# A change to a kernel

A Trainium2 kernel in raw Bass. Each change is traced through the code before it is run; then its result is given, and at the end why.

## The inputs

From the reference program:

~~~python
kernel_name = 'mk_perceiver_d1_seqx_r2_d00bf1'
~~~

The reference program's inputs, by name, type and shape:

~~~text
x: float32 [1, 512, 512]
ctx_1024: float32 [1, 8192, 512]
L0_xattn_Wq: float32 [512, 512]
L0_xattn_bq: float32 [512]
L0_xattn_Wk: float32 [512, 512]
L0_xattn_bk: float32 [512]
L0_xattn_Wv: float32 [512, 512]
L0_xattn_bv: float32 [512]
L0_xattn_Wo: float32 [512, 512]
L0_xattn_bo: float32 [512]
L0_attn_W_Q: float32 [512, 512]
L0_attn_W_K: float32 [512, 512]
L0_attn_W_V: float32 [512, 512]
L0_attn_W_O: float32 [512, 512]
L0_attn_q_ln_w: float32 [32]
L0_attn_q_ln_b: float32 [32]
L0_attn_k_ln_w: float32 [32]
L0_attn_k_ln_b: float32 [32]
L0_attn_sparse_W_V: float32 [16, 32, 128]
L0_attn_sparse_W_O: float32 [16, 128, 32]
L0_ffn_Wg: float32 [512, 8]
L0_ffn_W1: float32 [8, 512, 1024]
L0_ffn_b1: float32 [8, 1024]
L0_ffn_W2: float32 [8, 1024, 512]
L0_ffn_b2: float32 [8, 512]
~~~

## The kernel

This version passes the check below. Parts that the changes do not touch are left out, as marked.

~~~python
from contextlib import ExitStack
import concourse.bass as bass
from concourse import mybir
F32 = mybir.dt.float32
F32R = mybir.dt.float32r
BF16 = mybir.dt.bfloat16
U32 = mybir.dt.uint32
ALU = mybir.AluOpType
ACT = mybir.ActivationFunctionType
AX = mybir.AxisListType
P = 128
D = 512
DC = D // P
N = 512
NT = N // P
# ... lines 16 to 18 left out
KT = CH // P
H = 16
HD = D // H
HG = P // HD
G = H // HG
SCALE = HD ** -0.5
# ... lines 25 to 27 left out
E = 8
FF = 1024
FC = FF // P
NEG = -3.0e38
STK = 3 * HD
# ... lines 33 to 35 left out
RING = 3
BLOCKS = NCH // 2
PER_BLOCK = G * NT * 2
ITEMS = ([("k", 0), ("k", 1)]
# ... lines 40 to 47 left out
def allocators(nc, stack, tag):
    def sb(name, shape, dt=F32):
        return stack.enter_context(nc.sbuf_tensor(f"{tag}_{name}", shape, dt))
    def pb(name, shape, dt=F32):
        return stack.enter_context(nc.psum_tensor(f"{tag}_{name}", shape, dt))
    def sem(name):
        return stack.enter_context(nc.semaphore(f"{tag}_{name}"))
    return sb, pb, sem
# ... lines 56 to 60 left out
        mm = pe.matmul(out, left, right, start=(n == 0), stop=(n == 3 * len(a) - 1))
# ... lines 62 to 78 left out
def prepare(nc, c):
    c.spent = []
    with ExitStack() as stack:
        sb, pb, _ = allocators(nc, stack, "prep")
        def sem(name):
            c.spent.append(nc.alloc_semaphore(name=f"prep_{name}"))
# ... lines 85 to 91 left out
        hT = sb("hT", [P, DC, N])
        tp = [pb(f"tp{i}", [P, N]) for i in range(2)]
        qp = [pb(f"qp{i}", [P, N]) for i in range(2)]
        x_in, wq_in, wk_in, wv_in, small_in = (sem(n) for n in ("x_in", "wq_in", "wk_in", "wv_in", "small_in"))
        s_const, s_ident = sem("const"), sem("ident")
        s_stats, s_var, s_std, s_rstd, s_h = sem("stats"), sem("var"), sem("std"), sem("rstd"), sem("h")
        s_tp, s_hT, s_q, s_qT, s_qhi, s_qlo, s_whi, s_wlo = (
            sem(n) for n in ("tp", "hT", "q", "qT", "qhi", "qlo", "whi", "wlo"))
# ... lines 100 to 114 left out
        def _(pool):
            pool.memset(c.ident[:, :], 0.0).then_inc(s_ident, 1)
            pool.wait_ge(s_ident, 1)
            pool.affine_select(out=c.ident[:, :], in_=c.ident[:, :], compare_op=ALU.not_equal, fill=1.0,
# ... lines 119 to 126 left out
        def _(act):
# ... lines 128 to 131 left out
            for k in range(DC):
                act.wait_ge(s_tp, k + 1)
                act.activation(hT[:, k, :], tp[k % 2][:, :], ACT.Copy).then_inc(s_hT, 1)
            act.wait_ge(wk_in, 16)
            act.activation(c.wk_hi[:, :, :], w_raw["wk"][:, :, :], ACT.Copy).then_inc(s_whi, 1)
            act.wait_ge(small_in, 48)
            for g in range(G):
                act.wait_ge(s_q, g + 1)
                act.activation(h[:, g, :], qp[g % 2][:, :], ACT.Identity, bias=c.bq[:, g:g + 1]).then_inc(s_qT, 1)
                if g == 0:
                    act.wait_ge(wv_in, 16)
                    act.activation(c.wv_hi[:, :, :], w_raw["wv"][:, :, :], ACT.Copy).then_inc(s_whi, 1)
# ... lines 144 to 162 left out
        def _(pe):
            pe.wait_ge(s_ident, 2)
            pe.wait_ge(s_h, NT)
            for k in range(DC):
                if k >= 2:
                    pe.wait_ge(s_hT, k - 1)
                for t in range(NT):
                    mm = pe.transpose(tp[k % 2][:, t * P:(t + 1) * P], h[:, t, k * P:(k + 1) * P], c.ident[:, :])
# ... lines 171 to 188 left out
def layer_norm(dve, x, h, stats, mv, std, rstd, s_stats, s_var, s_std, s_rstd, s_h):
# ... lines 190 to 199 left out
    for t in range(NT):
        dve.tensor_scalar(h[:, t, :], x[:, t, :], mv[:, t, 0:1], rstd[:, t:t + 1],
                          ALU.subtract, ALU.mult).then_inc(s_h, 1)
def project_context(nc, c):
    STEPS = BLOCKS * PER_BLOCK
    FIRST = KT + 1
    WHOLE = 3 * DC
    WIDE, NARROW = WHOLE // 2, WHOLE // 3
    CUT = (WHOLE * (len(ITEMS) * KT - FIRST) - NARROW * (STEPS - 1)) // (WIDE - NARROW)
    ABS = 3
    kinds = [kind for kind, _ in ITEMS for _ in range(4)]
    def count(kind, o):
        return kinds[:o].count(kind)
    def begun(i):
        return WIDE * min(i, CUT) + NARROW * max(i - CUT, 0)
    def pieces(i):
        at, end = begun(i), min(begun(i + 1), WHOLE * (len(ITEMS) * KT - FIRST))
        while at < end:
            stop = min(end, at - at % WHOLE + WHOLE)
            yield FIRST + at // WHOLE, at % WHOLE, at % WHOLE + stop - at
            at = stop
    def finished(i):
        return [o for o, _, end in pieces(i - 1) if end == WHOLE] if i else []
    with ExitStack() as stack:
        sb, pb, _ = allocators(nc, stack, "ctx")
        used = []
        def sem(name):
            used.append(nc.alloc_semaphore(name=f"ctx_{name}"))
# ... lines 228 to 234 left out
        dif = pb("dif", [P, 2 * CH])
        tot = [pb(f"tot{i}", [P, 2 * CH]) for i in range(2)]
# ... lines 237 to 248 left out
        def _(sp):
# ... lines 250 to 252 left out
            def queries(half):
                for place_, part in ((0, f32(c.q_hi[:, :, :])), (1, f32(c.q_hi[:, :, :])), (2, c.q_lo)):
                    for j in range(HG):
                        heads = slice(H // 2 * half + j, H // 2 * half + H // 2, HG)
                        sp.dma_start(f32(c.stacks[HD * place_:HD * place_ + HD, heads, :]),
                                     part[HD * j:HD * j + HD, 2 * half:2 * half + 2, :]).then_inc(s_stack, 16)
            load(2)
            for o in range(4 * len(ITEMS)):
                kind, n = ITEMS[o // 4]
                at = o % 4
                if o % 4 == 2 and o // 4 + 3 < len(ITEMS):
                    load(o // 4 + 3)
                if at % 2 == 0 or n == 0 and kind == "k":
                    continue
                w, two = at // 2, slice(at - 1, at + 1)
                if kind == "k":
# ... lines 269 to 272 left out
                if at == 3 and o // 4 >= len(ITEMS) - RING and o // 4 < len(ITEMS) - 1:
# ... lines 274 to 295 left out
        def _(pe):
            def project(o, begin, end):
                kind, n = ITEMS[o // 4]
                b, at, out = o // 4 % RING, o % 4, proj[o % 2][:, :]
                if begin == 0:
                    if at == 0:
# ... lines 302 to 307 left out
                cols = slice(at * P, at * P + P)
                if kind == "k":
# ... lines 310 to 317 left out
            def scores(i, out, keys, done):
                m, g, t, half = place(i)
                for r in range(2):
                    rows = slice(HD * (2 * half + r), HD * (2 * half + r) + HD)
# ... lines 322 to 328 left out
            for i in range(STEPS):
                if i + 1 < STEPS:
# ... lines 331 to 339 left out
                if i + 1 < STEPS:
# ... lines 341 to 345 left out
        def _(act):
            def evacuate(o):
                kind, n = ITEMS[o // 4]
                at, bank = o % 4, proj[o % 2][:, :]
                act.wait_ge(s_out, o + 1)
                if kind == "k":
                    if n >= 2:
                        act.wait_ge(k_hi_out[n % 2][at // 2], 16 * (n // 2))
                        if n < 4:
                            act.wait_ge(s_pair0, 2 * at + 2)
                        else:
                            act.wait_ge(s_pair, 2 * (n // 2 - 1))
                    act.activation(k_hi[n % 2][:, at, :], bank, ACT.Identity, bias=c.bk[:, at:at + 1]).then_inc(k_hi_done, 1)
                else:
                    if n >= 1:
                        act.wait_ge(v_out[at // 2], 16 * n)
                    act.activation(v[:, :, at, :], bank.rearrange("p (g d) -> p g d", g=G), ACT.Copy).then_inc(v_done, 1)
            for o in range(4, FIRST):
                evacuate(o)
            for i in range(STEPS):
# ... lines 366 to 372 left out
        def _(dve):
            def low(o):
                kind, n = ITEMS[o // 4]
                at = o % 4
                if kind == "k":
                    if n >= 1:
                        dve.wait_ge(k_lo_out[at // 2], 16 * n)
                    dve.wait_ge(k_hi_done, count("k", o + 1))
                    dve.scalar_tensor_tensor(out=k_lo[:, at, :], in0=proj[o % 2][:, :], scalar=c.bk[:, at:at + 1],
                                             in1=f32(k_hi[n % 2][:, at, :]), op0=ALU.add, op1=ALU.subtract).then_inc(k_lo_done, 1)
                    if n == 1:
                        even, odd = f32(k_hi[0][:, at, :]), f32(k_hi[1][:, at, :])
                        dve.tensor_tensor(k_dif[0][:, at, :], even, odd, ALU.subtract).then_inc(s_pair0, 1)
                        dve.tensor_tensor(k_sum[0][:, at, :], even, odd, ALU.add).then_inc(s_pair0, 1)
            for o in range(4, FIRST):
                low(o)
            for i in range(STEPS):
# ... lines 390 to 392 left out
                for r in range(2):
                    at = (HG * g + 2 * half + r) * NT + t
                    dve.tensor_tensor_reduce(out=size[:, i % ABS, r * CH:(r + 1) * CH], in0=tot[i % 2][:, r * CH:(r + 1) * CH],
                                             in1=size[:, i % ABS, r * CH:(r + 1) * CH], scale=0.5, scalar=NEG,
                                             op0=ALU.add, op1=ALU.max, accum_out=best[:, at, m:m + 1]).then_inc(s_max, 1)
                for o in finished(i):
                    low(o)
            dve.wait_ge(s_max, 2 * STEPS)
            dve.tensor_reduce(c.neg[:, :, :].rearrange("p h t -> p (h t)"), best[:, :, :], AX.X, ALU.max).then_inc(s_best, 1)
            dve.wait_ge(s_best, 1)
def stack_copies(engine, stacks, part, place, s_copy):
    for j in range(HG):
        src, dst = part[HD * j:HD * j + HD, :, :], stacks[HD * place:HD * place + HD, j::HG, :]
        if engine.engine == mybir.EngineType.SP:
            engine.dma_start(f32(dst), src).then_inc(s_copy, 16)
        elif engine.engine == mybir.EngineType.Activation:
            engine.activation(dst, src, ACT.Copy).then_inc(s_copy, 1)
        else:
            engine.tensor_copy(dst, src).then_inc(s_copy, 1)
def attend_context(nc, c):
    CHUNKS = 3
    PER_G = NCH * KT
    TILES = G * PER_G
    SLOTS = 6
# ... lines 417 to 426 left out
    with ExitStack() as stack:
        sb, pb, sem = allocators(nc, stack, "att")
        kst = [sb(f"kst{b}", [STK + 2, HG, CH], F32R) for b in range(CHUNKS)]
        val = [sb(f"val{b}", [P, KT, P]) for b in range(CHUNKS)]
        pr = sb("pr", [P, SLOTS, HG, N])
        tot = [sb(f"tot{b}", [P, HG, N]) for b in range(2)]
        rs = sb("rs", [P, N])
        whole = sb("whole", [P, N])
        sc = [pb(f"sc{s}", [P, 2 * N]) for s in range(PAIRS)]
        o, den = pb("o", [P, N]), pb("den", [P, N])
# ... lines 437 to 440 left out
        s_rs, s_norm, s_out = sem("rs"), sem("norm"), sem("out")
# ... lines 442 to 447 left out
        xh = pr[:, (TILES - 2) % SLOTS - 2, :, :]
        banks = [sc[(2 * TILES - n) % PAIRS][:, half * N:(half + 1) * N] for n in (3, 2, 1) for half in range(2)]
        acc, tp = banks[0:NT], banks[NT:] + [o[:, :], den[:, :]]
        s_bo, bo_in = sem("bo"), sem("bo_in")
        s_mm, s_x, s_stats, s_rstd, s_var, s_std, s_h, s_tp, s_hT = (
            sem(n) for n in ("mm", "x", "stats", "rstd", "var", "std", "h", "tp", "hT"))
        block = stack.enter_context(nc.Block())
        s_shift, s_turned = sem("shift"), sem("turned")
        shift = c.yT[:, 0, :].rearrange("p (t w) -> p t w", w=P)
        stage, s_stage = c.yT[:, 1, :], sem("stage")
        parts = shift.rearrange("p t (j w) -> p j t w", w=HD)
        def turn(pe, out):
            for t in range(NT):
                mm = pe.transpose(out[:, t * P:(t + 1) * P], shift[:, t, :], c.ident[:, :])
            mm.then_inc(s_turned, 1)
        def take_row(engine, h, bank, done):
            j = h % HG
            src, dst = bank[HD * j:HD * j + 2, 0:N], c.stacks[MROW:MROW + 2, h, :]
            if engine.engine == mybir.EngineType.Activation:
                engine.activation(dst, src, ACT.Copy).then_inc(done, 1)
            else:
                engine.tensor_copy(dst, src).then_inc(done, 1)
        def weigh(engine, g):
            engine.tensor_tensor(c.aoT[:, g, :], whole[:, :], rs[:, :], ALU.mult).then_inc(s_norm, 1)
            engine.wait_ge(s_norm, g + 1)
            engine.tensor_scalar(c.aoT[:, g, :], c.aoT[:, g, :], c.bv[:, g:g + 1], None, ALU.add).then_inc(s_out, 1)
# ... lines 474 to 493 left out
        def _(sp):
            for m in range(G * NCH):
# ... lines 496 to 498 left out
                for row, part in ((0, 0), (1, 1), (2, 0)):
                    sp.dma_start(f32(kst[b][HD * row:HD * row + HD, :, :]),
                                 c.k_dram[chunk, g, part].rearrange("(j d) k -> d j k", j=HG)).then_inc(k_in[b], 16)
# ... lines 502 to 515 left out
        def _(pe):
# ... lines 517 to 521 left out
            def scores(pair):
                T, s = divmod(pair, 2)
                m, at = T // KT, T % KT * P
# ... lines 525 to 530 left out
                for r in range(2):
                    j = 2 * s + r
                    mm = pe.matmul(sc[pair % PAIRS][:, r * N:(r + 1) * N], kst[m % CHUNKS][:, j, at:at + P],
                                   c.stacks[0:STK + 2, HG * (T // PER_G) + j, :], start=True, stop=True)
                mm.then_inc(s_sc, 1)
            def weighted(T):
# ... lines 537 to 542 left out
                for j in range(HG):
                    at = slice(HD * j, HD * j + HD)
                    mm = pe.matmul(o[at, :], val[m % CHUNKS][:, T % KT, at], pr[:, T % SLOTS, j, :],
                                   start=first, stop=False, skip_group_check=True)
                mm.then_inc(s_pv, 1)
            def sums(b):
# ... lines 549 to 555 left out
                for j in range(HG):
                    mm = pe.matmul(den[HD * j:HD * j + HD, :], c.ones[:, :], tot[b % 2][:, j, :],
# ... lines 558 to 588 left out
            for t in range(NT):
                pe.wait_ge(s_h, t + 1)
                for k in range(DC):
                    mm = pe.transpose(tp[t][:, k * P:(k + 1) * P], xh[:, t, k * P:(k + 1) * P], c.ident[:, :])
                mm.then_inc(s_tp, 1)
        @block.scalar
        def _(act):
# ... lines 596 to 598 left out
            for T in range(TILES):
# ... lines 600 to 602 left out
                for s in range(2):
                    act.wait_ge(s_sc, 2 * T + s + 1)
                    act.activation(pr[:, T % SLOTS, 2 * s:2 * s + 2, :],
                                   sc[(2 * T + s) % PAIRS][:, :].rearrange("p (j q) -> p j q", j=2), ACT.Exp,
                                   scale=SCALE).then_inc(s_exp, 1)
            def turned_rows(t):
                act.wait_ge(s_tp, t + 1)
                act.activation(c.hT[:, :, t * P:(t + 1) * P], tp[t].rearrange("p (k q) -> p k q", k=DC),
                               ACT.Copy).then_inc(s_hT, 1)
# ... lines 612 to 619 left out
        def _(dve):
            def shifts(g):
                heads = slice(HG * g, HG * g + HG)
                dve.wait_ge(s_turned, g)
                dve.tensor_copy(parts[:, :, :, 0], f32(shift_hi[:, heads, :])).then_inc(s_shift, 1)
                dve.scalar_tensor_tensor(out=parts[:, :, :, 1], in0=c.neg[:, heads, :], scalar=-1.0, in1=f32(shift_hi[:, heads, :]),
                                         op0=ALU.mult, op1=ALU.subtract).then_inc(s_shift, 1)
            dve.memset(shift, 0.0).then_inc(s_shift, 1)
            dve.tensor_scalar(shift_hi[:, :, :], c.neg[:, :, :], -1.0, None, ALU.mult).then_inc(s_shift, 1)
# ... lines 629 to 633 left out
            def add(T):
# ... lines 635 to 639 left out
                if v == 1:
                    if b >= 2:
                        dve.wait_ge(s_sum, b - 1)
                    so_far = pr[:, (T - 1) % SLOTS, :, :]
# ... lines 644 to 646 left out
                dve.tensor_tensor(tot[b % 2][:, :, :], so_far, pr[:, T % SLOTS, :, :], ALU.add).then_inc(s_add, 1)
            def invert(g):
# ... lines 649 to 651 left out
                dve.reciprocal(rs[:, :], den[:, :]).then_inc(s_rs, 1)
# ... lines 653 to 683 left out
            def normalised(t):
# ... lines 685 to 687 left out
                dve.tensor_scalar(xh[:, t, :], c.x[:, t, :], mv[:, t, 0:1], rstd[:, t:t + 1],
                                  ALU.subtract, ALU.mult).then_inc(s_h, 1)
# ... lines 690 to 709 left out
def load_mixing(sp, c, s_mm):
    wv, wo = mixing_parts(c)
    for j in range(HG):
        sp.dma_start(wv[HD * j:HD * j + HD, :, :], c.dram["spVT"]).then_inc(c.mix_in, 16)
    sp.wait_ge(s_mm, NT)
    for i in range(2):
        part = c.dram["spOT"][:, HD // 2 * i:HD // 2 * i + HD // 2, :]
        for j in range(2 * HG):
            sp.dma_start(wo[i][H * j:H * j + H, :, :], part).then_inc(c.mix_in, 16)
# ... lines 719 to 722 left out
def load_affine(sp, c):
    for j in range(HG):
        sp.dma_start(c.aff[HD * j:HD * j + HD, :], c.dram["affine"]).then_inc(c.aff_in, 16)
def key_rows(engine, c, part, place, groups, done):
    for j in range(HG):
        src, dst = part[HD * j:HD * j + HD, groups, :], c.skst[HD * place:HD * place + HD, j::HG, :][:, groups, :]
        engine.dma_start(f32(dst), src).then_inc(done, 16)
def self_projections(nc, c):
    TILES = 2 * NT
    with ExitStack() as stack:
        sb, pb, sem = allocators(nc, stack, "sp")
# ... lines 734 to 742 left out
        raw = [pb(f"raw{n}", [P, D]) for n in range(TILES)]
        s_raw, s_total, s_mean, s_cen, s_sq, s_spread, s_var, s_std, s_rstd, s_nrm, s_tp, s_full, s_hi, s_lo, s_v, s_scaled = (
            sem(n) for n in ("raw", "total", "mean", "cen", "sq", "spread", "var", "std", "rstd", "nrm", "tp", "full", "hi",
# ... lines 746 to 749 left out
        def heads(ap):
            return ap.rearrange("p (h d) -> p h d", d=HD)
        def wide(ap):
            return ap.unsqueeze(2).broadcast_to([P, H, HD])
# ... lines 754 to 763 left out
        def _(pe):
# ... lines 765 to 769 left out
            def turn(n):
                pe.wait_ge(s_nrm, n + 1)
                for g in range(G):
                    mm = pe.transpose(raw[n][:, g * P:(g + 1) * P], cen[:, n % 3, g * P:(g + 1) * P], c.ident[:, :])
# ... lines 774 to 795 left out
        def _(dve):
            def spreads(n):
# ... lines 798 to 802 left out
                dve.tensor_scalar(std[:, n % 2, :], spread[:, n % 2, :], 1.0 / HD, EPS, ALU.mult, ALU.add).then_inc(s_var, 1)
            def centre(n):
# ... lines 805 to 807 left out
                dve.tensor_scalar(mean[:, n % 2, :], total[:, n, :], 1.0 / HD, None, ALU.mult).then_inc(s_mean, 1)
# ... lines 809 to 811 left out
                dve.tensor_tensor(heads(cen[:, n % 3, :]), heads(raw[n][:, :]), wide(mean[:, n % 2, :]),
                                  ALU.subtract).then_inc(s_cen, 1)
            def scale(n):
                dve.wait_ge(s_std, n + 1)
                dve.reciprocal(rstd[:, n % 2, :], std[:, n % 2, :]).then_inc(s_rstd, 1)
                dve.wait_ge(s_rstd, n + 1)
                dve.tensor_tensor(heads(cen[:, n % 3, :]), heads(cen[:, n % 3, :]), wide(rstd[:, n % 2, :]),
                                  ALU.mult).then_inc(s_nrm, 1)
            def low(n):
                kind, t = divmod(n, NT)
                at = slice(t * P, t * P + P)
                dve.wait_ge(s_hi, n + 1)
                dve.wait_ge(s_full, n + 1)
                dve.tensor_tensor(lo[kind][:, :, at], full[:, n % 2, :, :], f32(hi[kind][:, :, at]), ALU.subtract).then_inc(s_lo, 1)
            centre(0)
            for n in range(1, TILES):
                spreads(n - 1)
                centre(n)
                scale(n - 1)
                if n >= 3:
                    low(n - 3)
            spreads(TILES - 1)
            scale(TILES - 1)
            for n in range(TILES - 3, TILES):
                low(n)
            dve.wait_ge(s_lo, TILES)
        @block.scalar
        def _(act):
            def root(n):
                act.wait_ge(s_var, n + 1)
                act.activation(std[:, n % 2, :], std[:, n % 2, :], ACT.Sqrt).then_inc(s_std, 1)
            def square(n):
                if n >= 1:
                    act.wait_ge(s_spread, n)
                act.wait_ge(s_cen, n + 1)
                act.activation(sq[:, :], cen[:, n % 3, :], ACT.Square).then_inc(s_sq, 1)
            def affine(n):
                kind, t = divmod(n, NT)
                col = 2 * kind
                act.wait_ge(s_tp, n + 1)
                src = raw[n][:, :].rearrange("p (g q) -> p g q", g=G)
                act.activation(hi[kind][:, :, t * P:t * P + P], src, ACT.Identity,
                               scale=c.aff[:, col:col + 1], bias=c.aff[:, col + 1:col + 2]).then_inc(s_hi, 1)
                if n >= 2:
                    act.wait_ge(s_lo, n - 1)
                act.activation(full[:, n % 2, :, :], src, ACT.Identity,
                               scale=c.aff[:, col:col + 1], bias=c.aff[:, col + 1:col + 2]).then_inc(s_full, 1)
            act.wait_ge(c.aff_in, 16 * HG)
            act.activation(c.aff[:, 0:2], c.aff[:, 0:2], ACT.Copy, scale=SCALE).then_inc(s_scaled, 1)
            act.wait_ge(s_scaled, 1)
            for n in range(TILES):
                if n:
                    root(n - 1)
                square(n)
                if n >= 2:
                    affine(n - 2)
            root(TILES - 1)
            affine(TILES - 2)
            act.wait_ge(s_v, 1)
            act.activation(c.sval[:, 0, :], raw[0][:, :], ACT.Copy).then_inc(s_val, 1)
            affine(TILES - 1)
            act.wait_ge(s_hi, TILES)
            key_rows(act, c, f32(hi[1][:, :, :]), 2, slice(0, 1), c.s_copy[0])
            for t in range(1, NT):
                act.wait_ge(s_v, t + 1)
                act.activation(c.sval[:, t, :], raw[t][:, :], ACT.Copy).then_inc(s_val, 1)
            act.wait_ge(s_val, NT)
        @block.gpsimd
        def _(pool):
            pool.wait_ge(s_lo, TILES)
            key_rows(pool, c, f32(lo[1]), 1, slice(0, 1), c.s_copy[2])
# ... lines 883 to 890 stand in the diff
        pr = [c.swqT[:, :, :], c.swkT[:, :, :]]
        den = sb("den", [P, G, STEPS])
        inv = sb("inv", [P, G, STEPS])
        vm = sb("vm", [P, H])
# ... lines 895 to 907 stand in the diff
        block = stack.enter_context(nc.Block())
        SPOTS = HG * HG
        SHORT = N // H
        def place(i):
            g, r = divmod(i, STEPS)
            return g, r // HG, r % HG
        def spot(g, n):
# ... lines 915 to 928 stand in the diff
                key_rows(sp, c, part, at, slice(1, G), c.s_copy[1])
        @block.tensor
        def _(pe):
            def whole(i):
                g, t, j = place(i)
                if i >= FULL:
                    pe.wait_ge(s_exp, i - FULL + 1)
                if i == STEPS:
                    pe.wait_ge(c.s_copy[1], 16 * HG * 3)
                pe.matmul(full[i % FULL][:, :], c.stacks[0:STK, HG * g + j, t * P:(t + 1) * P], c.skst[0:STK, HG * g + j, :],
# ... lines 939 to 967 stand in the diff
            for i in range(FULL - 1):
                whole(i)
            for i in range(ALL):
# ... lines 971 to 982 stand in the diff
                act.wait_ge(s_tp, i + 1)
# ... lines 984 to 995 stand in the diff
                if i >= KEPT:
                    act.wait_ge(s_tp, i - KEPT + 1)
                act.activation(prob[:, i % KEPT, :], full[i % FULL][:, :], ACT.Exp, bias=c.neg[:, HG * g + j, t:t + 1],
# ... lines 999 to 1010 stand in the diff
        def _(pool):
            wv, wo = mixing_parts(c)
            pool.memset(c.mix_bv[:, :], 0.0).then_inc(s_bv, 1)
            pool.wait_ge(c.mix_in, 16 * 5 * HG)
            done = add_up(pool, om[:, 0:HD // 2], wo[0], room, s_om, 0)
            pool.wait_ge(s_om, done)
            done = add_up(pool, om[:, HD // 2:], wo[1], room, s_om, done)
            pool.wait_ge(s_om, done)
            done = add_up(pool, vm[:, :], wv, room, s_om, done)
            pool.wait_ge(s_om, done)
            pool.tensor_scalar(om[:, :], om[:, :], 1.0 / TOPM, None, ALU.mult).then_inc(s_om, 1)
            pool.wait_ge(s_om, done + 1)
            pool.wait_ge(s_bv, 1)
            for j in range(HG):
                rows_ = slice(HD * j, HD * j + HD)
                pool.tensor_scalar(c.mix_bv[rows_, H * j:H * j + H], vm[rows_, :], 1.0 / TOPM, None, ALU.mult).then_inc(s_bv, 1)
                pool.wait_ge(s_bv, 2 + j)
            bo = c.mix_bo
            for half in range(2):
                rows_ = slice(64 * half, 64 * half + 64)
                pool.tensor_copy(bo[rows_, :, :], om[rows_, :].unsqueeze(1).broadcast_to([64, HG, HD])).then_inc(s_bo, 1)
                pool.wait_ge(s_bo, 3 * half + 1)
                pool.affine_select(out=bo[rows_, :, :], in_=bo[rows_, :, :], compare_op=ALU.is_ge, fill=0.0, base=0,
                                   pattern=[[-H, HG], [0, HD]], channel_multiplier=1).then_inc(s_bo, 1)
                pool.wait_ge(s_bo, 3 * half + 2)
                pool.affine_select(out=bo[rows_, :, :], in_=bo[rows_, :, :], compare_op=ALU.is_ge, fill=0.0, base=H - 1,
                                   pattern=[[H, HG], [0, HD]], channel_multiplier=-1).then_inc(s_bo, 1)
# ... lines 1038 to 1050 stand in the diff
        def _(dve):
            def highest(i):
                g, t, j = place(i)
                dve.wait_ge(s_full, i + 1)
                dve.tensor_reduce(c.neg[:, HG * g + j, t:t + 1], full[i % FULL][:, :], AX.X, ALU.max, negate=True).then_inc(s_max, 1)
            def move(i):
                dve.wait_ge(s_tp, i + 1)
# ... lines 1058 to 1064 stand in the diff
                dve.wait_ge(s_inv, g + 1)
                if g >= 2:
                    dve.wait_ge(s_rs, g - 1)
                dve.tensor_copy(wide[:, g % 2, :].rearrange("p (n d) -> p n d", d=HD),
# ... lines 1069 to 1092 stand in the diff
    with ExitStack() as stack:
        sb, pb, sem = allocators(nc, stack, "mix")
        flat = c.hT
        blank = sb("blank", [P, D])
        z = sb("z", [P, 2, N])
        left = sb("left", [P, 2, N])
        best = sb("best", [P, 2, 8])
        zs = sb("zs", [P, 2, N])
        stats = sb("stats", [P, NT, 6])
        mv = sb("mv", [P, NT, 2])
        std = sb("std", [P, NT])
        rstd = sb("rstd", [P, NT])
        zp = [pb(f"zp{i}", [P, N]) for i in range(2)]
        yp = [pb(f"yp{i}", [P, N]) for i in range(2)]
        acc = pb("acc", [P, NT, D])
        tp = [bank[:, :].rearrange("p (k q) -> p k q", k=DC) for bank in (*zp, *yp)]
        s_zp, s_z, s_zs, s_y, s_yT, s_round, s_blank, s_wiped = (
            sem(n) for n in ("zp", "z", "zs", "y", "yT", "round", "blank", "wiped"))
        s_mm, s_stats, s_var, s_std, s_rstd, s_x, s_h, s_tp, s_hT = (
            sem(n) for n in ("mm", "stats", "var", "std", "rstd", "x", "h", "tp", "hT"))
        iota = sb("iota", [P, E])
        edges = sb("edges", [P, 3, E])
        shifted = sb("shifted", [P, E])
        below = sb("below", [P, E, 3, E])
        earlier = sb("earlier", [P, P])
        every = sb("every", [P, P])
        big = sb("big", [P, NT])
        ex = sb("ex", [P, NT, E])
        su = sb("su", [P, NT])
        ri = sb("ri", [P, NT])
        prob = sb("prob", [P, NT, E])
        top = sb("top", [P, NT, 8])
        idx = sb("idx", [P, NT, 8], U32)
        idf = sb("idf", [P, NT, 8])
        pick = sb("pick", [P, 2, NT, E])
        mask = sb("mask", [P, NT, E])
        score = sb("score", [P, NT, E])
        two = sb("two", [P, NT])
        rt = sb("rt", [P, NT])
        more = sb("more", [P, 3, E])
        extra = sb("extra", [P, E])
        reach = sb("reach", [P, E, 3, E])
        ahead = sb("ahead", [P, E])
        move = sb("move", [P, E])
        late = sb("late", [P, NT, E])
        place = sb("place", [P, NT, E])
        spots = sb("spots", [P, 2, NT, E])
        mine = sb("mine", [P, NT, E])
        lg = acc[:, :, 0:E]
        rank = zp[0][:, 0:(NT + 1) * E].rearrange("p (t e) -> p t e", t=NT + 1)
        count = rank[:, NT, :]
        turned = yp[0]
        s_lg, s_step, s_exp, s_set, s_mask, s_rank, s_score, s_turned, s_scT = (
            sem(n) for n in ("lg", "step", "exp", "set", "mask", "rank", "score", "turned", "scT"))
        s_sub, s_slot = sem("sub"), sem("slot")
        block = stack.enter_context(nc.Block())
        @block.sync
        def _(sp):
            sp.dma_start(c.wg[:, :, :], c.dram["Wg"].rearrange("(k p) e -> p k e", p=P)).then_inc(c.gate_in, 16)
            sp.dma_start(c.b2[:, :], c.dram["b2"]).then_inc(c.gate_in, 16)
            sp.dma_start(c.b1[:, :, :], c.dram["b1"]).then_inc(c.gate_in, 16)
            for e in range(AHEAD):
                sp.dma_start(c.w1[e][:, :, :], c.dram["W1"][e].rearrange("(k p) f -> p k f", p=P)).then_inc(c.in1[e], 16)
                if e < 2:
                    sp.dma_start(c.w2[e][:, :, :], c.dram["W2"][e].rearrange("(k p) d -> p k d", p=P)).then_inc(c.in2[e], 16)
            sp.wait_ge(s_blank, 1)
            sp.dma_start(c.rows_dram.rearrange("(n p) d -> p n d", p=P),
                         blank[:, :].unsqueeze(1).broadcast_to([P, E + SPILL, D])).then_inc(s_wiped, 16)
# ... lines 1161 to 1165 left out
        def _(pe):
# ... lines 1167 to 1169 left out
            for t in range(NT):
                pe.matmul(acc[:, t, :], c.ident[:, :], c.x[:, t, :], start=True, stop=False, skip_group_check=True)
# ... lines 1172 to 1188 left out
            def turn(t):
                pe.wait_ge(s_h, t + 1)
                for k in range(DC):
                    mm = pe.transpose(tp[t][:, k, :], c.h[:, t, k * P:(k + 1) * P], c.ident[:, :])
# ... lines 1193 to 1213 left out
            for t in range(NT):
                mm = pe.transpose(turned[0:E, t * P:(t + 1) * P], score[:, t, :], c.ident[:, :])
            mm.then_inc(s_turned, 1)
        @block.scalar
        def _(act):
            for i in range(2):
                act.wait_ge(s_zp, 2 * i + 2)
                act.activation(z[:, i, :], zp[i][:, :], ACT.Copy).then_inc(s_z, 1)
            for b in range(G):
                act.wait_ge(s_y, b + 1)
                act.activation(c.yT[:, b, :], yp[b % 2][:, :], ACT.Copy).then_inc(s_yT, 1)
            def turned_rows(t):
                act.wait_ge(s_tp, t + 1)
                act.activation(c.hT[:, :, t * P:(t + 1) * P], tp[t], ACT.Copy).then_inc(s_hT, 1)
            for t in range(NT):
                act.wait_ge(s_stats, 2 * t + 1)
                act.activation(c.x[:, t, :], acc[:, t, :], ACT.Copy).then_inc(s_x, 1)
# ... lines 1231 to 1238 left out
            act.activation(c.scT[:, :], turned[0:E, :], ACT.Copy).then_inc(s_scT, 1)
            act.wait_ge(s_scT, 1)
        @block.vector
        def _(dve):
# ... lines 1243 to 1262 left out
            def keep(i):
                dve.wait_ge(s_round, struck[i])
                dve.scalar_tensor_tensor(out=zs[:, i, :], in0=left[:, i, :], scalar=NEG, in1=z[:, i, :],
                                         op0=ALU.is_equal, op1=ALU.mult).then_inc(s_zs, 1)
# ... lines 1267 to 1288 left out
            def normalised(t):
# ... lines 1290 to 1293 left out
                dve.tensor_scalar(c.h[:, t, :], c.x[:, t, :], mv[:, t, 0:1], rstd[:, t:t + 1],
                                  ALU.subtract, ALU.mult).then_inc(s_h, 1)
# ... lines 1296 to 1308 left out
            def wide(ap):
# ... lines 1310 to 1318 left out
            dve.tensor_tensor(ex[:, :, :], lg[:, :, :], wide(big[:, :]), ALU.subtract).then_inc(s_sub, 1)
# ... lines 1320 to 1322 left out
            step(dve.tensor_tensor(prob[:, :, :], ex[:, :, :], wide(ri[:, :]), ALU.mult))
            tops = [go(dve.max(out=top[:, t, :], in_=prob[:, t, :])) for t in range(NT)]
            for t in range(NT):
                dve.wait_ge(s_step, tops[t])
                indexed = go(dve.max_index(out=idx[:, t, :], in_max=top[:, t, :], in_values=prob[:, t, :]))
# ... lines 1328 to 1338 left out
            go(dve.tensor_tensor(c.share[:, :, :], pairs(top), rt[:, :].unsqueeze(1).broadcast_to([P, 2, NT]), ALU.mult))
            dve.wait_ge(s_mask, 1)
            step(dve.tensor_tensor(mine[:, :, :], prob[:, :, :], mask[:, :, :], ALU.mult))
            dve.tensor_tensor(score[:, :, :], mine[:, :, :], wide(rt[:, :]), ALU.mult).then_inc(s_score, 1)
            dve.wait_ge(s_rank, 1)
            step(dve.tensor_tensor(more[:, :, :], count.unsqueeze(1).broadcast_to([P, 3, E]), edges[:, :, :], ALU.is_gt))
            reached = go(dve.tensor_tensor(reach[:, :, :, :], more[:, :, :].unsqueeze(1).broadcast_to([P, E, 3, E]),
                                           below[:, :, :, :], ALU.mult))
# ... lines 1347 to 1349 left out
            placed = go(dve.scalar_tensor_tensor(out=place[:, :, :], in0=tall(iota[:, :]), scalar=128.0, in1=rank[:, 0:NT, :],
                                                 op0=ALU.mult, op1=ALU.add))
            dve.wait_ge(s_step, led)
            moved = go(dve.scalar_tensor_tensor(out=move[:, :], in0=ahead[:, :], scalar=128.0, in1=shifted[:, :],
                                                op0=ALU.mult, op1=ALU.add))
# ... lines 1355 to 1357 left out
            step(dve.scalar_tensor_tensor(out=late[:, :, :], in0=rank[:, 0:NT, :], scalar=128.0, in1=tall(move[:, :]),
                                          op0=ALU.is_ge, op1=ALU.mult))
            dve.wait_ge(s_step, placed)
            step(dve.tensor_tensor(place[:, :, :], place[:, :, :], late[:, :, :], ALU.add))
            step(dve.tensor_tensor(spots[:, :, :, :], pick[:, :, :, :], both(place[:, :, :]), ALU.mult))
# ... lines 1363 to 1386 left out
def experts(nc, c):
    TILES = E + SPILL
    KEPT = TILES - 2
    with ExitStack() as stack:
        sb, pb, sem = allocators(nc, stack, "ex")
# ... lines 1392 to 1403 left out
        hp = [pb(f"hp{i}", [P, FC, P]) for i in range(2)]
        yp = [pb(f"yp{i}", [P, D]) for i in range(2)]
        tx = pb("tx", [P, DC, P])
        spare = pb("spare", [P, D])
# ... lines 1408 to 1411 left out
        own, *part = [c.aoT[:, n, :].rearrange("p (t q) -> p t q", q=P) for n in range(3)]
# ... lines 1413 to 1417 left out
        s_own, s_bias, s_plus, s_step, s_part, s_turn, s_back, s_last, s_full = (
            sem(n) for n in ("own", "bias", "plus", "step", "part", "turn", "back", "last", "full"))
# ... lines 1420 to 1459 left out
        def _(pool):
# ... lines 1461 to 1464 left out
            for b in range(2):
                pool.wait_ge(y_out[b], 16 * ((KEPT + 1 - b) // 2))
# ... lines 1467 to 1476 left out
        def _(pe):
            def turn_rows(tau):
# ... lines 1479 to 1481 left out
                for k in range(DC):
                    mm = pe.transpose(tx[:, k, :], xin[tau % XIN][:, k * P:(k + 1) * P], c.ident[:, :])
# ... lines 1484 to 1496 left out
            def turn_shares(n):
# ... lines 1498 to 1501 left out
                for t in range(NT):
                    mm = pe.transpose(tx[:, t, :], part[n][:, t, :], c.ident[:, :])
                mm.then_inc(s_turn, 1)
            def join(n):
                tau = KEPT + n
# ... lines 1507 to 1559 left out
        def _(act):
            for tau in range(TILES):
# ... lines 1562 to 1569 left out
                for f in range(FC):
                    half, at = divmod(f, FC // 2)
                    if at == 0:
                        act.wait_ge(s_hp, 2 * tau + half + 1)
                    act.activation(hid[tau % 2][:, f, :], hp[tau % 2][:, f, :], ACT.Relu, bias=b1[:, f, :]).then_inc(s_hid, 1)
                if tau + 1 < TILES:
# ... lines 1576 to 1578 left out
                    for q in range(4):
                        fs = slice(QUARTER * q, QUARTER * q + QUARTER)
                        act.activation(w2_hi[:, fs, :], w2[tau % 2][:, fs, :], ACT.Copy).then_inc(s_hid, 1)
        @block.vector
        def _(dve):
# ... lines 1584 to 1612 left out
            def shares(n):
                step(dve.tensor_scalar(off[:, :, :], c.where[:, :, :], float(P * (KEPT + n)), None, ALU.subtract))
                for t in range(NT):
                    step(dve.tensor_scalar(part[n][:, t, :], c.number[:, :], off[:, 0, t:t + 1], c.share[:, 0, t:t + 1],
                                           ALU.is_equal, ALU.mult))
                    step(dve.tensor_scalar(own[:, t, :], c.number[:, :], off[:, 1, t:t + 1], c.share[:, 1, t:t + 1],
                                           ALU.is_equal, ALU.mult))
                    step(dve.tensor_tensor(part[n][:, t, :], part[n][:, t, :], own[:, t, :], ALU.add))
                dve.sem_inc(s_part, 1)
# ... lines 1622 to 1647 left out
            for tau in range(TILES):
# ... lines 1649 to 1660 left out
                if tau in (2, 3):
                    shares(tau - 2)
            for t in range(NT):
                dve.wait_ge(g_in[t], 32)
                for k in range(2):
# ... lines 1666 to 1669 left out
                    dve.scalar_tensor_tensor(out=c.x[:, t, :], in0=gy[:, 2 * t + k, :], scalar=c.share[:, k, t:t + 1],
                                             in1=c.x[:, t, :], op0=ALU.mult, op1=ALU.add).then_inc(s_x, 1)
# ... lines 1672 to 1676 left out
def perceiver_layer(nc, dram):
# ... lines 1678 to 1683 left out
    with ExitStack() as whole:
        sb, pb, sem = allocators(nc, whole, "g")
        c.ident = sb("ident", [P, P])
        c.ones = sb("ones", [P, HD])
        c.x = sb("x", [P, NT, D])
        c.hT = sb("hT", [P, DC, N])
        c.bq, c.bk, c.bv = sb("bq", [P, DC]), sb("bk", [P, DC]), sb("bv", [P, DC])
        c.neg = sb("neg", [P, H, NT])
        c.stacks = sb("stacks", [P, H, N], F32R)
        with ExitStack() as first:
            sb, pb, sem = allocators(nc, first, "f")
            c.q_hi, c.q_lo = sb("q_hi", [P, G, N], F32R), c.hT
# ... lines 1696 to 1703 left out
            c.proj = [pb(f"proj{i}", [P, CH]) for i in range(2)]
# ... lines 1705 to 1711 left out
        with ExitStack() as own:
            sb, pb, sem = allocators(nc, own, "o")
            c.swoT = sb("swoT", [P, DC, D])
            c.aoT = sb("aoT", [P, G, N])
            c.yT = sb("yT", [P, G, N])
            c.mix_bv, c.mix_bo = sb("mix_bv", [P, HG * H]), sb("mix_bo", [P, HG, HD])
# ... lines 1718 to 1720 left out
            with ExitStack() as attention:
                sb, pb, sem = allocators(nc, attention, "a")
# ... lines 1723 to 1726 left out
                c.skst = sb("skst", [STK + 2, H, N], F32R)
                c.sval = sb("sval", [P, NT, D])
                c.own_hi = [sb(f"own_hi{n}", [P, G, N], F32R) for n in range(2)]
                c.own_pr = sb("own_pr", [P, 2, HG, N])
# ... lines 1731 to 1734 left out
            with ExitStack() as ffn:
                sb, pb, sem = allocators(nc, ffn, "m")
# ... lines 1737 to 1749 left out
                c.share = sb("share", [P, 2, NT])
                c.where = sb("where", [P, 2, NT])
                c.number = sb("number", [P, P])
                c.scT = sb("scT", [E, N])
# ... lines 1754 to 1756 left out
def kernel(**inputs):
# ... lines 1758 to 1780 left out
    dram = {n: nc.dram_tensor(f"in_{n}", v.shape, _mybir.dt.from_np(v.dtype), kind="ExternalInput").ap()
            for n, v in arrays.items()}
    dram["out"] = nc.dram_tensor("out_0", (N, D), F32, kind="ExternalOutput").ap()
    perceiver_layer(nc, dram)
    r = _run(nc, [{f"in_{n}": v for n, v in arrays.items()}], core_ids=[0])
    return r.results[0]["out_0"].reshape(1, N, D)
~~~

## The check

Each version is built for the chip and then run in the instruction-level simulator with its race detector on. The run must end, and the outputs must be finite and agree with the reference within bounds. A version can fail by a data race, a semaphore race, a deadlock, NaN or inf, wrong values, a read of memory that it has not written, or a refusal by the build. The simulator fills memory that was never written with NaN and refuses most reads of bytes that still belong to an earlier tile.

## Change 1, to the kernel above

~~~diff
--- before.py
+++ after.py
@@ -883,8 +883,10 @@
 def self_attend(nc, c):
     STEPS = HG * NT
     ALL = G * STEPS
-    FULL = 3
+    FULL = 4
     KEPT = 3
+    BANKS = 3
+    LATE = 2
     with ExitStack() as stack:
         sb, pb, sem = allocators(nc, stack, "sa")
         prob = sb("prob", [P, KEPT, N])
@@ -895,13 +897,12 @@
         om = sb("om", [P, HD])
         held = sb("held", [P, 2, N])
         wide = sb("wide", [P, 2, N])
-        share = sb("share", [P, N])
+        share = sb("share", [P, 2, N])
         room = sb("room", [P, 2, N])[:, :, :].rearrange("p n (h m) -> p (n h) m", m=TOPM // 2)
         flat = c.hT
         full = [pb(f"full{n}", [P, N]) for n in range(FULL)]
-        tp = [pb(f"tp{n}", [P, N]) for n in range(2)]
-        o = [pb(f"o{n}", [P, N]) for n in range(2)]
-        rs = pb("rs", [P, N])
+        tp = [pb(f"tp{n}", [P, N]) for n in range(BANKS)]
+        o = pb("o", [P, N])
         s_full, s_max, s_exp, s_tp, s_even, s_odd, s_pv, s_inv, s_rs, s_wide, s_share, s_take = (
             sem(n) for n in ("full", "max", "exp", "tp", "even", "odd", "pv", "inv", "rs", "wide", "share", "take"))
         s_om, s_bv, s_bo, s_place, s_late, s_moved = (sem(n) for n in ("om", "bv", "bo", "place", "late", "moved"))
@@ -915,14 +916,31 @@
             j, i = divmod(n, HG)
             rows_in, rows_out = slice(HD * j, HD * j + HD), slice(HD * i, HD * i + HD)
             out = flat[rows_out, :, :].rearrange("d b (t g j) -> d b t g j", g=G, j=HG)[:, :, :, g, j]
-            return out, held[rows_in, g % 2, :].rearrange("d (b i t) -> d b i t", i=HG, t=SHORT)[:, :, i, :]
+            parts = [ap[rows_in, g % 2, :].rearrange("d (b i t) -> d b i t", i=HG, t=SHORT)[:, :, i, :] for ap in (held, share)]
+            return out, *parts
         def by_vector(i):
-            return i % HG == HG - 1
+            return i % HG == 1
         def moved_out(engine, i):
             if by_vector(i):
                 engine.wait_ge(s_odd, i // HG + 1)
             else:
-                engine.wait_ge(s_even, (HG - 1) * (i // HG) + i % HG + 1)
+                engine.wait_ge(s_even, (HG - 1) * (i // HG) + (1, 1, 2, 3)[i % HG])
+        turned = []
+        for i in range(ALL):
+            turned.append(("head", i))
+            if i % STEPS == LATE and i > STEPS:
+                turned.append(("share", i // STEPS - 1))
+        turned.append(("share", G - 1))
+        def bank(kind, n):
+            return tp[turned.index((kind, n)) % BANKS]
+        def bank_free(engine, kind, n):
+            at = turned.index((kind, n)) - BANKS
+            if at >= 0:
+                kind, n = turned[at]
+                if kind == "head":
+                    moved_out(engine, n)
+                else:
+                    engine.wait_ge(s_share, n + 1)
         @block.sync
         def _(sp):
             for part, at in ((f32(c.own_hi[1][:, :, :]), 0), (f32(c.own_hi[1][:, :, :]), 2), (f32(c.own_lo[1]), 1)):
@@ -939,29 +957,27 @@
                           start=True, stop=True).then_inc(s_full, 1)
             def turn(i):
                 pe.wait_ge(s_exp, i + 1)
-                if i >= 2:
-                    moved_out(pe, i - 2)
+                bank_free(pe, "head", i)
                 for u in range(NT):
-                    mm = pe.transpose(tp[i % 2][:, u * P:(u + 1) * P], prob[:, i % KEPT, u * P:(u + 1) * P], c.ident[:, :])
+                    mm = pe.transpose(bank("head", i)[:, u * P:(u + 1) * P], prob[:, i % KEPT, u * P:(u + 1) * P], c.ident[:, :])
                 mm.then_inc(s_tp, 1)
             def weighted(unit):
                 g, t = divmod(unit, NT)
-                for j in (HG - 2, HG - 1):
+                for j in (1, HG - 1):
                     moved_out(pe, HG * unit + j)
-                if t == 0 and g >= 2:
-                    pe.wait_ge(s_take, g - 1)
+                if t == 0 and g >= 1:
+                    pe.wait_ge(s_take, g)
                 for u in range(NT):
                     for j in range(HG):
                         at = slice(HD * j, HD * j + HD)
-                        mm = pe.matmul(o[g % 2][at, t * P:(t + 1) * P], c.sval[:, u, P * g + HD * j:P * g + HD * j + HD],
+                        mm = pe.matmul(o[at, t * P:(t + 1) * P], c.sval[:, u, P * g + HD * j:P * g + HD * j + HD],
                                        pr[unit % 2][:, j, u * P:(u + 1) * P], start=(u == 0), stop=(u == NT - 1))
                 mm.then_inc(s_pv, 1)
             def shares(g):
                 pe.wait_ge(s_wide, g + 1)
-                if g:
-                    pe.wait_ge(s_share, g)
+                bank_free(pe, "share", g)
                 for t in range(NT):
-                    mm = pe.transpose(rs[:, t * P:(t + 1) * P], wide[:, g % 2, t * P:(t + 1) * P], c.ident[:, :])
+                    mm = pe.transpose(bank("share", g)[:, t * P:(t + 1) * P], wide[:, g % 2, t * P:(t + 1) * P], c.ident[:, :])
                 mm.then_inc(s_rs, 1)
             pe.wait_ge(c.s_copy[0], 16 * HG * 5)
             pe.wait_ge(c.s_copy[2], 16 * HG)
@@ -971,12 +987,12 @@
                 if i + FULL - 1 < ALL:
                     whole(i + FULL - 1)
                 turn(i)
+                if i % STEPS == LATE and i > STEPS:
+                    shares(i // STEPS - 1)
                 if i % HG == 1 and i > HG:
                     weighted(i // HG - 1)
-                if i % STEPS == 2 and i > STEPS:
-                    shares(i // STEPS - 1)
+            shares(G - 1)
             weighted(G * NT - 1)
-            shares(G - 1)
         @block.scalar
         def _(act):
             def move(i):
@@ -984,12 +1000,12 @@
                 unit = i // HG
                 if unit >= 2:
                     act.wait_ge(s_pv, unit - 1)
-                act.activation(pr[unit % 2][:, i % HG, :], tp[i % 2][:, :], ACT.Copy).then_inc(s_even, 1)
+                act.activation(pr[unit % 2][:, i % HG, :], bank("head", i)[:, :], ACT.Copy).then_inc(s_even, 1)
             def shares(g):
                 act.wait_ge(s_rs, g + 1)
-                if g:
-                    act.wait_ge(s_take, g)
-                act.activation(share[:, :], rs[:, :], ACT.Copy).then_inc(s_share, 1)
+                if g >= 2:
+                    act.wait_ge(s_place, SPOTS * (g - 1))
+                act.activation(share[:, g % 2, :], bank("share", g)[:, :], ACT.Copy).then_inc(s_share, 1)
             for i in range(ALL):
                 g, t, j = place(i)
                 act.wait_ge(s_max, i + 1)
@@ -999,12 +1015,13 @@
                                accum_out=den[:, g, HG * t + j:HG * t + j + 1]).then_inc(s_exp, 1)
                 if i and not by_vector(i - 1):
                     move(i - 1)
-                if i % STEPS == 4 and i > STEPS:
+                if i % STEPS == LATE + 1 and i > STEPS:
                     shares(i // STEPS - 1)
+            move(ALL - 1)
             shares(G - 1)
             act.wait_ge(s_take, G)
             for n in range(6, 12):
-                out, values = spot(G - 1, n)
+                out, values, _ = spot(G - 1, n)
                 act.activation(out, values, ACT.Copy).then_inc(s_moved, 1)
             act.wait_ge(s_moved, 6)
         @block.gpsimd
@@ -1038,13 +1055,14 @@
                 pool.wait_ge(s_bo, 3 * half + 3)
             for g in range(G - 1):
                 pool.wait_ge(s_take, g + 1)
+                pool.wait_ge(s_share, g + 1)
                 for n in range(SPOTS):
-                    out, values = spot(g, n)
-                    pool.tensor_copy(out, values).then_inc(s_place, 1)
+                    out, values, part = spot(g, n)
+                    pool.tensor_tensor(out, values, part, ALU.mult).then_inc(s_place, 1)
                     pool.wait_ge(s_place, SPOTS * g + n + 1)
             pool.wait_ge(s_take, G)
             for n in range(12, SPOTS):
-                out, values = spot(G - 1, n)
+                out, values, _ = spot(G - 1, n)
                 pool.tensor_copy(out, values).then_inc(s_place, 1)
                 pool.wait_ge(s_place, SPOTS * (G - 1) + n - 11)
         @block.vector
@@ -1058,7 +1076,7 @@
                 unit = i // HG
                 if unit >= 2:
                     dve.wait_ge(s_pv, unit - 1)
-                dve.tensor_copy(pr[unit % 2][:, i % HG, :], tp[i % 2][:, :]).then_inc(s_odd, 1)
+                dve.tensor_copy(pr[unit % 2][:, i % HG, :], bank("head", i)[:, :]).then_inc(s_odd, 1)
             def invert(g):
                 dve.wait_ge(s_exp, STEPS * (g + 1))
                 dve.reciprocal(inv[:, g, :], den[:, g, :]).then_inc(s_inv, 1)
@@ -1069,24 +1087,27 @@
                                 inv[:, g, :].unsqueeze(2).broadcast_to([P, STEPS, HD])).then_inc(s_wide, 1)
             def take(g):
                 dve.wait_ge(s_pv, NT * (g + 1))
-                dve.wait_ge(s_share, g + 1)
                 if g >= 2:
                     dve.wait_ge(s_place, SPOTS * (g - 1))
-                dve.tensor_tensor(held[:, g % 2, :], o[g % 2][:, :], share[:, :], ALU.mult).then_inc(s_take, 1)
+                if g < G - 1:
+                    dve.tensor_copy(held[:, g % 2, :], o[:, :]).then_inc(s_take, 1)
+                else:
+                    dve.wait_ge(s_share, g + 1)
+                    dve.tensor_tensor(held[:, g % 2, :], o[:, :], share[:, g % 2, :], ALU.mult).then_inc(s_take, 1)
             for n in range(ALL):
                 highest(n)
-                if n >= 3 and by_vector(n - 3):
-                    move(n - 3)
-                if n % STEPS == 2 and n > STEPS:
+                if n >= 4 and by_vector(n - 4):
+                    move(n - 4)
+                if n % STEPS == LATE and n > STEPS:
                     invert(n // STEPS - 1)
-                if n % STEPS == 9 and n > STEPS:
+                if n % STEPS == 8 and n > STEPS:
                     take(n // STEPS - 1)
-            move(ALL - 1)
+            move(ALL - HG + 1)
             invert(G - 1)
             take(G - 1)
             dve.wait_ge(s_take, G)
             for n in range(6):
-                out, values = spot(G - 1, n)
+                out, values, _ = spot(G - 1, n)
                 dve.tensor_copy(out, values).then_inc(s_late, 1)
             dve.wait_ge(s_late, 6)
 def mix_and_route(nc, c):
~~~

### Trace

1. Hunks in order.
- Constants: FULL 3 to 4, plus BANKS=3 and LATE=2.
- Buffers: `share` becomes [P, 2, N]; tp goes from 2 to 3 banks, o from 2 to 1, and rs is dropped.
- `spot` returns a third view, over `share`.
- `by_vector` becomes i % 4 == 1; `moved_out` gets a new table; `turned`, `bank` and `bank_free` are new.
- PE: turn, weighted and shares use the new banks and waits; share order changes and the tail is reordered.
- ACT: move, shares and the tail change (s_share, s_place).
- Pool: a multiply replaces the copy, with a wait on s_share.
- DVE: move, take, loop distances and tail change.

2. PSUM space. Each [P, N] fp32 tensor is 512 × 4 = 2048 bytes, one bank. Before: 3 + 2 + 2 + 1 = 8. After: 4 + 3 + 1 = 8. It fits the 8 banks per partition. SBUF grows by 2 KiB per partition; several allocations are left out, so the total cannot be formed.

3. The sequence `turned`, with STEPS=16 and ALL=64. Heads 0..18 are at 0..18, share 0 at 19, heads 19..34 at 20..35, share 1 at 36, heads 35..50 at 37..52, share 2 at 53, heads 51..63 at 54..66, share 3 at 67. PE issues turn(18) and then shares(0) at i=18, likewise at 34 and 50, and shares(3) after the loop. The issue order matches the list.

4. Does `moved_out` name the right counts? ACT moves i%4 = 0, 2, 3, so each unit adds 3 to s_even, and `(1, 1, 2, 3)[i % HG]` gives positions 1, 2, 3. Head 7 needs 3 + 3 = 6, which is the sixth ACT move. DVE moves 1, 5, 9, ..., so head 5 needs s_odd 2. Each counter has one incrementing engine, moving heads in ascending order. Counts agree.

5. Bank reuse. turn(3), position 3, waits for head 0: s_even 1. turn(4) waits for head 1: s_odd 1. share 0 (position 19) follows head 16: s_even 13. Head 21 (position 22) follows share 0: s_share 1. share 3 (position 67) follows position 64, head 61: s_odd 16. In every case the last reader of the bank increments the awaited semaphore, so PE cannot write a bank being read. The PSUM collision rule in the Trainium skill is met for tp.

6. Can the vector move stall PE? DVE does move(i) after highest(i+4); that needs whole(i+4), issued at PE iteration i+1. whole(i+4) waits for exp(i). Away from the shares, the dependent turn is turn(i+3), later on PE. First trip: move(1) follows highest(5), whole(5) is issued at PE i=2, and turn(4) needs it at i=4. Middle: move(17) follows highest(21), with whole(21) issued at i=18, and head 20's bank belongs to head 18, so only head 19 needs head 17. Last: the loop ends with move(57) at n=61; `move(ALL - HG + 1)` is move(61). None is missing.

7. ACT. At i=19 it runs exp(19), move(18), shares(0). shares(0) needs s_rs 1, from PE at i=18 after `pe.wait_ge(s_wide, g + 1)`, which DVE feeds at n=18 through invert(0), needing s_exp 16. Nothing there needs exp(20). The bank wait for head 21 on s_share 1 is met because shares(0) precedes exp(20). The tail's `move(ALL - 1)` handles head 63, now an ACT head; head 62 is moved at i=63.

8. One o bank. Could weighted(4) overwrite o while take(0) reads it? `if t == 0 and g >= 1: pe.wait_ge(s_take, g)` stops that. Could it deadlock? weighted(4) is at PE i=21. take(0) is at DVE n=24, after highest(24), whose whole(24) is issued at PE i=21 before turn(21) and before weighted(4); whole(24) waits for exp(20). take(0) needs s_pv 4, from weighted(3) at i=17. It is met. Group 3: weighted(12) at i=53, take(2) at n=56, whole(56) issued at i=53; same result. With distance 9, whole(57) would come at i=54, so the move to 8 matters.

9. pr and weighted. weighted(unit) waits for heads j=1 and j=3. The s_even value 3·unit + 3 also counts j=0 and 2. The write of pr[unit % 2] waits s_pv unit-1, completion of unit-2. For unit 6, move(24) needs s_pv 5, weighted(4), which step 8 releases. Within o, each column block restarts with start=True; the Trainium skill's PSUM page says this clears bits, not data, so finished columns keep their values.

10. full with four banks. whole(i) waits s_exp i-3, meaning exp(i-4) is complete; exp itself followed s_max, so both readers are done. whole(16) keeps its s_copy[1] wait. prob still waits for turn(i-3).

11. Pool multiply. Group g reads held and share after s_take g+1 and s_share g+1. Both inputs start on `rows_in`, shape [32, 4, 32]; the output has the same shape. All operands are SBUF, legal for GpSimd. Each step waits its own s_place, so the Trainium skill's warning that Pool instructions do not order the eight cores is covered. Values: groups 0..2 multiply in pool, group 3 in take(3), and the final copies read that product. Each group gets its factor once.

12. Reuse of share and held. share[0] is rewritten for g=2 after s_place 16, share[1] for g=3 after 32; held is rewritten under the same counts. Is 16 reachable when ACT stops at i=51? Pool group 0 needs s_take 1 and s_share 1, from n=24 and i=19. For 32 it needs s_take 2 and s_share 2, from n=40 and i=35. Pool's earlier weight work waits on mix_in 320, matching 4 + 16 copies of 16. No cycle. take(3) itself waits s_share 4.

13. Tail. DVE runs move(61), invert(3); PE runs shares(3), then weighted(15), which needs heads 61 and 63. ACT has move(63) before shares(3). take(3) needs s_pv 16 and s_share 4, both available without s_take 4. ACT, pool and DVE spots follow s_take 4. All engines end.

14. Weighing. `spot` has all four callers unpacking three values. The riskiest new access is the single o bank, refilled by weighted(4g) and closed by `pe.wait_ge(s_take, g)` with take at n%16 == 8; share's rewrite is closed by s_place. No fault was met. The SBUF total is the remaining unknown. The forecast is a pass.

Verdict before the run: it passes the check (chance of passing: 88 in 100).

### Result

The version passed the check. It also gave the right result on a Trainium2 chip.

## Why change 1 passed

A near version deadlocked:

~~~text
DeadlockException: Deadlock detected!
simulate(): machine quiescent with 17 timeline(s) still parked — deadlock:
  Core 0: PE is stuck at I-13535 (Matmult, kernel.py:980): sa_odd (Sem138) is 15 and must be >= 16. Everything found on this core that adds to it has run; DVE I-14272 (TensorCopy, kernel.py:1079) is the last in program order.
  Core 0: PL is stuck at I-14076 (TensorCopy, kernel.py:1066): sa_take (Sem183) is 3 and must be >= 4. DVE I-14285 (TensorTensor, kernel.py:1096) would add 1, but comes 1 instruction after I-14284, where DVE
~~~

From that version to this one:

~~~diff
--- before.py
+++ after.py
@@ -1103,4 +1103,5 @@
                 if n % STEPS == 8 and n > STEPS:
                     take(n // STEPS - 1)
+            move(ALL - HG + 1)
             invert(G - 1)
             take(G - 1)
~~~

The easiest place to break is the drain after DVE's head loop. With `return i % HG == 1` and `if n >= 4 and by_vector(n - 4)`, the last in-loop vector move is `move(57)` at n = 61. Head 61 would need n = 65, but the loop stops at 63. `move(ALL - HG + 1)` is move(61), and it supplies the sixteenth `s_odd`.

The near version lacks only that line, and its message fits: `sa_odd` is 15 and must be >= 16. The first unmet wait on PE is in the tail `shares(G - 1)`. Share 3 is position 67, so its bank comes from position 64, head 61, and `bank_free` asks for `s_odd` 16. `weighted(15)` stands behind it and needs head 61 too, so `s_pv` never reaches 16. DVE's `take(3)` therefore cannot run; the message is cut off there, but that is the likely DVE stop. Pool's tail then stays parked with `sa_take` 3 of 4.

The rule comes from the code and the message: an increment left out of the program cannot satisfy a later wait. The chip run of the passing version also gave the right result; the near version was not run on a chip in what is printed.

The trace in hindsight. The forecast was right. Step 6 decided it: "the loop ends with move(57) at n=61; `move(ALL - HG + 1)` is move(61)". Step 5 had already named the exact wait, "head 61: s_odd 16", which the near version fails. Step 12 leans on `add_up`, whose body is left out, and step 2 leaves the SBUF total unformed; the pass settles both, since the build fitted and the run ended. The single `o` bank and the reuse of `share` also held in the simulator and on the chip.

To carry over. When a change moves which items an engine handles, or the lag at which it handles them, list the items the loop leaves over and check that the tail issues each one before another engine's final count waits on it.
